# A change to a kernel

A Trainium2 kernel in Tile for eight cores. Each change is traced through the code before it is run; then its result is given, and at the end why.

## The inputs

From the reference program:

~~~python
kernel_name = 'mk_conv_preact_d2_conv_nchw8_71512b'
_drawn_inputs = setup_float32
def setup_float32(seed: int = 0):
    np.random.seed(seed)
    _w = jnp.asarray
    def _rec_inputs():
        import jax
        import jax.numpy as jnp
        _gk = jax.random.key(0)
        x = -9.629e-05 + 1 * jax.random.normal(jax.random.fold_in(_gk, 1), (8, 8, 1024, 1024), jnp.float32)
        return x
    x = _rec_inputs()
    def _L0_conv_setup():
        import jax, jax.numpy as jnp
        import numpy as np
        import math
        B, C_IN, C_OUT = (32, 8, 8)
        H, W = (1024, 1024)
        KH, KW = (3, 3)
        STRIDE = 1
        PAD = 1
        key = jax.random.key(0)
        k1, k2, k3 = jax.random.split(key, 3)
        stdv = math.sqrt(1.0 / (C_IN * KH * KW))
        x = jax.random.normal(k1, (B, C_IN, H, W), dtype=jnp.float32)
        weight = jax.random.uniform(k2, (C_OUT, C_IN, KH, KW), dtype=jnp.float32, minval=-stdv, maxval=stdv)
        bias = jax.random.uniform(k3, (C_OUT,), dtype=jnp.float32, minval=-stdv, maxval=stdv)
        return {'input': x, 'weight': weight, 'bias': bias}
    _L0_conv_all = _L0_conv_setup()
    _L0_conv_in = {k: v for k, v in _L0_conv_all.items() if k in ('weight', 'bias', )}
    del _L0_conv_all
    def _L1_conv_setup():
        import jax, jax.numpy as jnp
        import numpy as np
        key = jax.random.key(0)
        k1, k2, k3 = jax.random.split(key, 3)
        x = jax.random.normal(k1, (16, 8, 1024, 1024), dtype=jnp.float32)
        weight = jax.random.normal(k2, (8, 8, 3, 3), dtype=jnp.float32) * 0.1
        bias = jax.random.normal(k3, (8,), dtype=jnp.float32) * 0.1
        return {'x': x, 'weight': weight, 'bias': bias}
    _L1_conv_all = _L1_conv_setup()
    _L1_conv_in = {k: v for k, v in _L1_conv_all.items() if k in ('weight', 'bias', )}
    del _L1_conv_all
    return {
        "x": x,
        "L0_conv_weight": _L0_conv_in["weight"],
        "L0_conv_bias": _L0_conv_in["bias"],
        "L1_conv_weight": _L1_conv_in["weight"],
        "L1_conv_bias": _L1_conv_in["bias"],
    }
def setup_float32(seed=0):
    import zlib
    import numpy as np
    out = dict(_drawn_inputs(seed))
    spreads = {}
    factors = {}
    for name, (base, spread) in spreads.items():
        noise = np.random.default_rng([zlib.crc32(name.encode()), seed]).standard_normal(out[name].shape)
        drawn = base * np.exp(spread * noise) if base else spread * noise
        out[name] = jnp.asarray(drawn.astype(out[name].dtype))
    for name, factor in factors.items():
        out[name] = (out[name] * factor).astype(out[name].dtype)
    return out
def setup_inputs():
    return {k: jnp.asarray(v).astype(jnp.bfloat16) for k, v in setup_float32(0).items()}
~~~

## The kernel

This version passes the check below.

~~~python
import numpy as np
import concourse.bass as bass
from concourse import mybir
from concourse.expressions import smax, smin
from concourse.libnrt import PhysicalAddress, get_dma_mask_from_physical, logical_to_physical_core_id
BF = mybir.dt.bfloat16
F32 = mybir.dt.float32
A = mybir.ActivationFunctionType
ALU = mybir.AluOpType
ET = mybir.EngineType
AX = mybir.AxisListType
NIMG = 8
C = 1024
CP = 1026
RING = 6
NORM = float(2 * 1024 * 1024)
PHYS = [[logical_to_physical_core_id(lg, nid, trn_type="TRN2") for lg in range(128)] for nid in range(2)]
GROUPS = [list(range(8))]
class Geo:
    def __init__(self, rows, nb, col):
        self.rows, self.nb, self.col = rows, nb, col
        self.off = 136 if rows == 146 else 116
        self.own = 8 if rows == 146 else 4
        self.order = list(range(1, nb - 1)) + [0, nb - 1]
        ng = rows // 16
        self.groups = []
        for g in [*range(1, ng), 0]:
            self.groups.append((16 * g, 16, self.pieces(16 * g, 16)))
        if rows % 16:
            self.groups.append((16 * ng, 4, self.pieces(16 * ng, 4)))
        else:
            self.groups.append(self.groups.pop(ng - 2))
        pos = {b: k for k, b in enumerate(self.order)}
        self.ready = [max(pos[b] for b, *_ in ps) for _, _, ps in self.groups]
    def pieces(self, r0, n):
        out, r = [], r0
        while r < r0 + n:
            last = r >= 12 * (self.nb - 1)
            b = self.nb - 1 if last else r // 12
            j = r - self.off if last else r % 12
            k = min(12 - j, r0 + n - r)
            out.append((b, j, k, r - r0))
            r += k
        return out
G8 = Geo(128, 11, 24)
G7 = Geo(146, 13, 0)
ACTPOS = (1, 3, 6, 8)
def geo(i):
    return G8 if i < 2 else G7
def input_shard_spec():
    return {}
def _tables():
    p = np.arange(128)
    row, ch = p // 8, p % 8
    grp = ch // 2
    onehot = (grp[:, None] == np.arange(4)[None, :]).astype(np.float32)
    core = np.zeros((8, 128, 56), np.float32)
    def own(idx, lo, up):
        j = row - idx
        return ((j >= lo) & (j < up)).astype(np.float32)[:, None] * onehot
    for pid in range(8):
        for g, w, last in ((G7, pid - 1, 6), (G8, pid, 7)):
            o = g.col
            m = np.ones((128, 4), np.float32)
            if w == 0:
                m[row < 2, 0] = 0
                m[row < 1, 2] = 0
            if w == last:
                m[row >= 14, 1] = 0
                m[row == 13, 3] = 0
            core[pid, :, o:o + 4] = m
            core[pid, :, o + 4:o + 8] = 1 - m
            if w < 0:
                continue
            hi = 12 if g is G8 or w == last else 10
            core[pid, :, o + 8:o + 12] = own(2, 0, 12) * ((g.nb - 1) * 1024 / NORM)
            core[pid, :, o + 12:o + 16] = own(2, g.own, hi) * (1024 / NORM)
            core[pid, :, o + 16:o + 20] = own(1, 0, 12) / NORM
            core[pid, :, o + 20:o + 24] = own(1, g.own, hi) / NORM
        core[pid, :, 48:52] = own(2, 0, 12) / NORM
        core[pid, :, 52:56] = own(2, 0, 12) * ((G8.nb - 1 - len(ACTPOS)) * 1024 / NORM)
    mask = np.zeros((128, 3, 14), np.float32)
    ident = np.zeros((128, 3, 112), np.float32)
    for kh in range(3):
        for o in range(14):
            mask[row - o == kh, kh, o] = 1
    for o in range(14):
        for c in range(8):
            ident[(row == o + 1) & (ch == c), 1, o * 8 + c] = 1
    shared = np.concatenate([mask.reshape(128, -1), ident.reshape(128, -1)], 1)
    sel = np.zeros((4, 128), np.float32)
    sel[grp, p] = 1
    rep = np.zeros((8, 128), np.float32)
    rep[ch, p] = 1
    return core, shared, sel, rep
def kernel(tc, ins, outs):
    nc = tc.nc
    x, out = ins["x"], outs[0]
    core_np, shared_np, sel_np, rep_np = _tables()
    bf = np.dtype(mybir.dt.np(BF))
    d_core = nc.inline_tensor(core_np, name="d_core")
    d_shared = nc.inline_tensor(shared_np.astype(bf), name="d_shared")
    d_sel = nc.inline_tensor(sel_np, name="d_sel")
    d_rep = nc.inline_tensor(rep_np.astype(bf), name="d_rep")
    pid = nc.sync.partition_id()
    base7 = nc.sync.snap(smax(pid - 1, 0) * 146)
    base8 = nc.sync.snap(pid * 128)
    from contextlib import ExitStack
    with ExitStack() as es:
        pool = es.enter_context(tc.sbuf_pool(name="big", bufs=1))
        small = es.enter_context(tc.sbuf_pool(name="small", bufs=2))
        psum = es.enter_context(tc.psum_pool(name="psum", bufs=3))
        psmall = es.enter_context(tc.psum_pool(name="psmall", bufs=2))
        es.enter_context(tc.manual_schedule(engines={ET.Pool, ET.SP, ET.PE, ET.Activation, ET.DVE}))
        X = [pool.tile([128, 13, CP], BF, name=f"x{q}") for q in range(2)]
        Y = [pool.tile([112, 13, CP], BF, name=f"y{q}") for q in range(2)]
        L = [pool.tile([128, 7, CP], BF, name=f"land{q}") for q in range(RING)]
        core = pool.tile([128, 56], F32, name="core")
        shared = pool.tile([128, 42 + 336], BF, name="shared")
        sel = pool.tile([4, 128], F32, name="sel")
        rep = pool.tile([8, 128], BF, name="rep")
        wc = [pool.tile([8, 73], BF, name=f"wc{q}") for q in range(2)]
        T = [pool.tile([128, 3, 112], BF, name="T0"), pool.tile([128, 3, 96], BF, name="T1")]
        rs_ = [pool.tile([128, 73], F32, name=f"rs{q}") for q in range(2)]
        eps = pool.tile([128, 1], F32, name="eps")
        junk = pool.tile([128, C], BF, name="junk")
        junk2 = pool.tile([128, C], BF, name="junk2")
        zero = pool.tile([128, 512], BF, name="zero")
        recv = [pool.tile([4, 8, 2], F32, name=f"recv{q}") for q in range(2)]
        dummy = pool.tile([128, 1], F32, name="dummy")
        nc.vector.memset(eps[:], 1e-5)
        nc.vector.memset(zero[:], 0.0)
        for q in range(2):
            nc.gpsimd.memset(X[q][:, G8.nb:13, :], 0.0)
        nc.scalar.dma_start(out=shared[:], in_=d_shared[:])
        nc.scalar.dma_start(out=rep[:], in_=d_rep[:])
        for q, nm in enumerate(("L0", "L1")):
            with nc.allow_non_contiguous_dma(reason="tiny weights"):
                nc.scalar.dma_start(out=wc[q][:, 0:72].rearrange("i (k o) -> i k o", o=8), in_=ins[f"{nm}_conv_weight"][:].rearrange("o i kh kw -> i (kh kw) o"))
                nc.scalar.dma_start(out=wc[q][:, 72:73], in_=ins[f"{nm}_conv_bias"][:].unsqueeze(1))
        nc.scalar.dma_start(out=core[:], in_=d_core[bass.ds(nc.scalar.partition_id(), 1)].rearrange("a p f -> (a p) f"))
        nc.scalar.dma_start(out=sel[:], in_=d_sel[:])
        nc.scalar.activation(dummy[:], eps[:], A.Sqrt)
        def load(i):
            g = geo(i)
            base = base8 if g is G8 else base7
            xt = X[i % 2]
            xv = x[i].rearrange("c r w -> r c w")
            def go():
                for b in g.order:
                    if b == 0:
                        nc.sync.dma_start(out=xt[16:128, 0, 1:1025], in_=xv[bass.ds(base, 14)])
                        nc.sync.dma_start(out=xt[0:16, 0, 1:1025], in_=xv[bass.ds(smax(base - 2, 0), 2)])
                    elif b == g.nb - 1:
                        nc.sync.dma_start(out=xt[0:112, b, 1:1025], in_=xv[bass.ds(base + (g.off - 2), 14)])
                        nc.sync.dma_start(out=xt[112:128, b, 1:1025], in_=xv[bass.ds(smin(base + (g.off + 12), 1022), 2)])
                    else:
                        nc.sync.dma_start(out=xt[:, b, 1:1025], in_=xv[bass.ds(base + (12 * b - 2), 16)])
            if i < 2:
                go()
            else:
                with tc.If(pid > 0):
                    go()
        load(0)
        load(1)
        masks = shared[:, 0:42].rearrange("p (k o) -> p k o", k=3)
        ident = shared[:, 42:378].rearrange("p (k m) -> p k m", k=3)
        def warm(n):
            ps = psum.tile([128, C], F32, name="ps", tag="conv")
            for _ in range(n):
                nc.tensor.matmul(ps[:, 0:512], lhsT=zero[:, 0:128], rhs=zero[:], start=True, stop=True)
        def spread(q):
            r = psmall.tile([128, 128], F32, name="r", tag="ps")
            nc.tensor.matmul(r[:, 0:73], lhsT=rep[:], rhs=wc[q][:], start=True, stop=True)
            nc.scalar.activation(rs_[q][:], r[:, 0:73], A.Identity)
        def build(q):
            no = 14 if q == 0 else 12
            t = T[q][:].rearrange("p k (o c) -> p k o c", c=8)
            tmp = small.tile([128, 3, no * 8], BF, name="tmp", tag="tmp", bufs=1)
            tv = tmp[:].rearrange("p k (o c) -> p k o c", c=8)
            for kh in range(3):
                mb = masks[:, kh, 0:no].unsqueeze(2).to_broadcast([128, no, 8])
                for kw in range(3):
                    rb = rs_[q][:, kh * 24 + kw * 8:kh * 24 + kw * 8 + 8].unsqueeze(1).to_broadcast([128, no, 8])
                    nc.gpsimd.tensor_tensor((t if kh == 0 else tv)[:, kw], mb, rb, ALU.mult)
                if kh:
                    nc.gpsimd.tensor_tensor(T[q][:], T[q][:], tmp[:], ALU.add)
        def bn_new():
            return small.tile([128, 13, 2, 6], F32, name="bn", tag="bn", bufs=2)
        def bn_block(i, bn, b):
            for h in range(2):
                nc.vector.bn_stats(bn[:, b, h, :], X[i % 2][:, b, 1 + 512 * h:513 + 512 * h])
        def bn_end(i, bn):
            nb = geo(i).nb
            ag = small.tile([128, 2, 2], F32, name="ag", tag="ag")
            nc.vector.bn_aggr(ag[:, 0, :], bn[:, 0:nb - 1].rearrange("p a b s -> p (a b s)"))
            nc.vector.bn_aggr(ag[:, 1, :], bn[:, nb - 1].rearrange("p b s -> p (b s)"))
            sq = small.tile([128, 2], F32, name="sq", tag="sq")
            nc.vector.tensor_tensor(sq[:], ag[:, :, 0], ag[:, :, 0], ALU.mult)
            nc.vector.tensor_tensor(ag[:, :, 1], ag[:, :, 1], sq[:], ALU.add)
            o = geo(i).col
            return [(ag[:, 0, :], o + 8), (ag[:, 1, :], o + 12)]
        nx = [0]
        def exchange(parts):
            pr = psmall.tile([128, 128], F32, name="pr", tag="ps")
            mine = small.tile([4, 2], F32, name="mine", tag="mine")
            k = parts[0][0].shape[0]
            for j, (ap, o) in enumerate(parts):
                nc.tensor.matmul(pr[0:4, 0:2], lhsT=core[0:k, o:o + 4], rhs=ap, start=j == 0, stop=j == len(parts) - 1)
            nc.vector.tensor_copy(mine[:], pr[0:4, 0:2])
            return send_stats(mine)
        def exchange_y(i, acc):
            g = geo(i)
            nb = g.nb
            pr = psmall.tile([128, 128], F32, name="pr", tag="ps")
            mine = small.tile([4, 2], F32, name="mine", tag="mine")
            prv = pr[0:4, 0:2 * nb].rearrange("p (b s) -> p b s", s=2)
            nc.tensor.matmul(prv[:, 0:nb - 1], lhsT=core[0:112, g.col + 16:g.col + 20], rhs=acc[:, 0:nb - 1, :], start=True, stop=True)
            nc.tensor.matmul(prv[:, nb - 1], lhsT=core[0:112, g.col + 20:g.col + 24], rhs=acc[:, nb - 1, :], start=True, stop=True)
            nc.vector.tensor_reduce(out=mine[:], in_=prv.rearrange("p b s -> p s b"), axis=AX.X, op=ALU.add)
            return send_stats(mine)
        def send_stats(mine):
            rv = recv[nx[0] % 2]
            nx[0] += 1
            with tc.collective(replica_groups=GROUPS, shared_outs=[rv[:]], sems=1, stream="st") as cc:
                inc = cc.remote_dma_broadcast_einops(rv[:], mine[:], remote_sem=cc.sems[0], repeat="R p f -> S p R f")
                cc.wait_inc(cc.sems[0], inc, acquire=[rv[:]])
            return rv
        def prep(i, rv, q):
            g = geo(i)
            kk, mm = (128, 112) if q == 0 else (112, 96)
            pb = psmall.tile([128, 128], F32, name="pb", tag="ps")
            nc.tensor.matmul(pb[:, 0:16], lhsT=sel[:], rhs=rv[:].rearrange("p r s -> p (r s)"), start=True, stop=True)
            dst = (X if q == 0 else Y)[i % 2]
            st = small.tile([128, 8], F32, name="st", tag="st", bufs=4)
            nc.vector.tensor_reduce(out=st[:, 0:2], in_=pb[:, 0:16].rearrange("p (r s) -> p s r", s=2), axis=AX.X, op=ALU.add)
            nc.vector.scalar_tensor_tensor(out=st[:, 2:3], in0=st[:, 0:1], scalar=st[:, 0:1], in1=st[:, 1:2], op0=ALU.mult, op1=ALU.subtract)
            nc.vector.tensor_scalar(st[:, 2:3], st[:, 2:3], -1.0, 0.0, ALU.mult, ALU.max)
            nc.scalar.activation(st[:, 3:4], st[:, 2:3], A.Sqrt, bias=eps[:])
            hl = small.tile([128, 2], BF, name="hl", tag="hl", bufs=4)
            nc.vector.tensor_copy(hl[:, 0:1], st[:, 0:1])
            nc.vector.tensor_copy(dst[0:kk, 0:g.nb, 0:CP:CP - 1], hl[0:kk, 0:1].unsqueeze(2).to_broadcast([kk, g.nb, 2]))
            nc.vector.tensor_tensor(hl[:, 1:2], st[:, 0:1], hl[:, 0:1], ALU.subtract)
            nc.vector.reciprocal(st[:, 4:5], st[:, 3:4])
            w = small.tile([128, 3, 112], BF, name="w", tag="w", bufs=4)
            for kw in range(3):
                nc.vector.scalar_tensor_tensor(out=w[0:kk, kw, 0:mm], in0=T[q][0:kk, kw], scalar=st[0:kk, 4:5], in1=ident[0:kk, kw, 0:mm], op0=ALU.mult, op1=ALU.add)
            nc.vector.tensor_tensor(st[:, 5:6], rs_[q][:, 72:73], st[:, 0:1], ALU.add)
            nc.vector.tensor_scalar(st[:, 6:8], core[:, g.col + 4 + 2 * q:g.col + 6 + 2 * q], hl[:, 0:1], None, ALU.mult)
            return dict(i=i, q=q, w=w, st=st, hl=hl, pb=pb, c=None)
        def prep_tail(P):
            i, q, w, st, hl, pb = P["i"], P["q"], P["w"], P["st"], P["hl"], P["pb"]
            g = geo(i)
            kk, mm = (128, 112) if q == 0 else (112, 96)
            dst = (X if q == 0 else Y)[i % 2]
            for j in range(6):
                kw, s = j // 2, j % 2
                nc.tensor.matmul(pb[0:mm, 32:33], lhsT=w[0:kk, kw, 0:mm], rhs=hl[0:kk, s:s + 1], start=j == 0, stop=j == 5)
            c = small.tile([112, 1], F32, name="c", tag="c", bufs=4)
            nc.vector.tensor_tensor(c[0:mm], st[0:mm, 5:6], pb[0:mm, 32:33], ALU.subtract)
            lo, up = (0, 16) if q == 0 else (0, 8)
            l = g.nb - 1
            m = g.col + 2 * q
            nc.vector.tensor_scalar(dst[lo:up, 0, :], dst[lo:up, 0, :], core[lo:up, m:m + 1], st[lo:up, 6:7], ALU.mult, ALU.add)
            nc.vector.tensor_scalar(dst[96:kk, l, :], dst[96:kk, l, :], core[96:kk, m + 1:m + 2], st[96:kk, 7:8], ALU.mult, ALU.add)
            P["c"] = c
        def conv(P, b):
            i, q, w = P["i"], P["q"], P["w"]
            src = (X if q == 0 else Y)[i % 2]
            kk, mm = (128, 112) if q == 0 else (112, 96)
            ps = psum.tile([128, C], F32, name="ps", tag="conv")
            for kw in range(3):
                for h in range(2):
                    nc.tensor.matmul(ps[0:mm, h * 512:h * 512 + 512], lhsT=w[0:kk, kw, 0:mm], rhs=src[0:kk, b, h * 512 + kw:h * 512 + kw + 512], start=kw == 0, stop=kw == 2)
            if P["c"] is None:
                prep_tail(P)
            return ps
        def c0blk(P, acc, b):
            ps = conv(P, b)
            yb = Y[P["i"] % 2][:, b, 1:1025]
            nc.scalar.activation(yb, ps[0:112], A.Identity, bias=P["c"][:], accum_out=acc[:, b, 0:1])
            nc.vector.scalar_tensor_tensor(out=junk[0:112], in0=yb, scalar=1.0, in1=yb, op0=ALU.mult, op1=ALU.mult, accum_out=acc[:, b, 1:2])
        def c1blk(P, b):
            ps = conv(P, b)
            nc.scalar.activation(Y[P["i"] % 2][0:96, b, 1:1025], ps[0:96], A.Identity, bias=P["c"][0:96])
        ns = [0]
        def step(i, grp, split=False):
            g = geo(i)
            r0, n, pieces = grp
            k = ns[0]
            ns[0] += 1
            land = L[k % RING]
            yt = Y[i % 2]
            with tc.collective(replica_groups=GROUPS, shared_outs=[land[:]], sems=2, stream=f"s{k % 4}") as cc:
                for arm in tc.SwitchCoreId([ET.Pool], n=256):
                    ph = PHYS[arm.node_id_4 & 1]
                    r = arm.logical % 8
                    root = arm.logical - r
                    tgt = PhysicalAddress.from_phys(ph[root])
                    if r == 0:
                        cc.wait_entry_barrier(synchronizes=[land[:]])
                        for q, (a, z) in enumerate(((0, 3), (3, 7))):
                            inc = sum(bin(get_dma_mask_from_physical(ph[root + s + 1], ph[root])).count("1") for s in range(a, z))
                            cc.wait_inc(cc.sems[q], inc, acquire=[land[:, a:z]])
                    else:
                        m = get_dma_mask_from_physical(arm.pa.phys, tgt.phys)
                        sem = cc.sems[0 if r <= 3 else 1].sem
                        pcs = [([yt[8 * j:8 * (j + c), b]], [bass.Dst(land[8 * d:8 * (d + c), r - 1], rid=tgt.rid, pnc=tgt.pnc, write_sem=sem)]) for b, j, c, d in pieces]
                        cc.remote_dma_fused([bass.RemoteDMATransfer(dma_engine_mask=m, pieces=pcs)])
            ov = out[i].rearrange("c r w -> r c w")
            def store(s):
                first = (s + 1 if g is G8 else s) * g.rows + r0
                rows = n if n == 16 or s == 6 else 2
                nc.sync.dma_start(out=ov[first:first + rows], in_=land[0:8 * rows, s, 1:1025])
            def local():
                if g is G8:
                    for b, j, c, d in pieces:
                        nc.sync.dma_start(out=ov[r0 + d:r0 + d + c], in_=yt[8 * j:8 * (j + c), b, 1:1025])
            with tc.If(pid == 0):
                local()
                for s in range(3 if split else 7):
                    store(s)
            if split:
                with tc.If(pid == 0):
                    for s in range(3, 7):
                        store(s)
        spread(0)
        warm(16)
        spread(1)
        bn = bn_new()
        accx = small.tile([128, 2, len(ACTPOS)], F32, name="accx", tag="accx", bufs=1)
        g = geo(0)
        for k, b in enumerate(g.order):
            if k in ACTPOS:
                j = ACTPOS.index(k)
                xb = X[0][:, b, 1:1025]
                nc.scalar.activation(junk2[:], xb, A.Identity, accum_out=accx[:, 0, j:j + 1])
                nc.scalar.activation(junk2[:], xb, A.Square, accum_out=accx[:, 1, j:j + 1])
            else:
                bn_block(0, bn, b)
        build(0)
        warm(12)
        ag = small.tile([128, 3, 2], F32, name="ag0", tag="ag0", bufs=1)
        bnp = small.tile([128, G8.nb, 12], F32, name="bnp", tag="bnp", bufs=1)
        dv = [b for k, b in enumerate(g.order[:-1]) if k not in ACTPOS]
        for j, b in enumerate(dv):
            nc.gpsimd.tensor_copy(bnp[:, j, :], bn[:, b].rearrange("p h s -> p (h s)"))
        nc.vector.tensor_reduce(out=ag[:, 2, :], in_=accx[:], axis=AX.X, op=ALU.add)
        nc.vector.bn_aggr(ag[:, 0, :], bnp[:, 0:len(dv)].rearrange("p a s -> p (a s)"))
        nc.vector.bn_aggr(ag[:, 1, :], bn[:, g.nb - 1].rearrange("p b s -> p (b s)"))
        sq = small.tile([128, 2], F32, name="sq", tag="sq")
        nc.vector.tensor_tensor(sq[:], ag[:, 0:2, 0], ag[:, 0:2, 0], ALU.mult)
        nc.vector.tensor_tensor(ag[:, 0:2, 1], ag[:, 0:2, 1], sq[:], ALU.add)
        rv = exchange([(ag[:, 0, :], 52), (ag[:, 1, :], g.col + 12), (ag[:, 2, :], 48)])
        bn1 = bn_new()
        o1 = list(geo(1).order)
        for _ in range(2):
            bn_block(1, bn1, o1.pop(0))
        warm(8)
        P0 = prep(0, rv, 0)
        warm(6)
        build(1)
        acc = small.tile([112, 13, 2], F32, name="acc", tag="acc")
        for k, b in enumerate(g.order):
            c0blk(P0, acc, b)
            if k in (2, 5, 8):
                bn_block(1, bn1, o1.pop(0))
        load(2)
        rv = exchange_y(0, acc)
        for _ in range(2):
            bn_block(1, bn1, o1.pop(0))
        warm(8)
        P1 = prep(0, rv, 1)
        warm(6)
        bnx = bn1
        left = o1
        for i in range(NIMG):
            g = geo(i)
            todo = list(zip(g.ready, g.groups))
            done = [0]
            more = i + 1 < NIMG
            def c1(n):
                for _ in range(n):
                    if done[0] == g.nb:
                        return
                    c1blk(P1, g.order[done[0]])
                    while todo and todo[0][0] <= done[0]:
                        step(i, todo.pop(0)[1], split=i == 0 and len(todo) == len(g.groups) - 1)
                    done[0] += 1
            if more:
                if i == 0:
                    c1(2)
                for b in left:
                    bn_block(i + 1, bnx, b)
                rv = exchange(bn_end(i + 1, bnx))
                c1(2)
                P0 = prep(i + 1, rv, 0)
                c1(1)
                acc = small.tile([112, 13, 2], F32, name="acc", tag="acc")
                gn = geo(i + 1)
                if i + 2 < NIMG:
                    bnx = bn_new()
                    left = list(geo(i + 2).order)
                else:
                    left = []
                n1 = g.nb - 4 - done[0]
                sent = 0
                for k, b in enumerate(gn.order):
                    c0blk(P0, acc, b)
                    if left:
                        bn_block(i + 2, bnx, left.pop(0))
                    want = (k + 1) * n1 // gn.nb
                    c1(want - sent)
                    sent = want
                if i + 3 < NIMG:
                    load(i + 3)
                rv = exchange_y(i + 1, acc)
                c1(3)
                P1n = prep(i + 1, rv, 1)
                c1(99)
                P1 = P1n
            else:
                c1(99)
~~~

## The check

Each version is built for the chip and then run in the instruction-level simulator with its race detector on. The run must end, and the outputs must be finite and agree with the reference within bounds. A version can fail by a data race, a semaphore race, a deadlock, NaN or inf, wrong values, a read of memory that it has not written, or a refusal by the build. The simulator fills memory that was never written with NaN and refuses most reads of bytes that still belong to an earlier tile. Tile gives a tile its slot at its first write; tiles of one tag take their slots in the order in which the code first writes them, while other ready work may be reordered; a deadlock over slots is found when the kernel is built.

## Change 1, to the kernel above

~~~diff
--- before.py
+++ after.py
@@ -130,17 +130,17 @@
         dummy = pool.tile([128, 1], F32, name="dummy")
         nc.vector.memset(eps[:], 1e-5)
         nc.vector.memset(zero[:], 0.0)
-        for q in range(2):
-            nc.gpsimd.memset(X[q][:, G8.nb:13, :], 0.0)
+        nc.scalar.activation(dummy[:], eps[:], A.Sqrt)
+        def weights(eng, q, nm):
+            with nc.allow_non_contiguous_dma(reason="tiny weights"):
+                eng.dma_start(out=wc[q][:, 0:72].rearrange("i (k o) -> i k o", o=8), in_=ins[f"{nm}_conv_weight"][:].rearrange("o i kh kw -> i (kh kw) o"))
+                eng.dma_start(out=wc[q][:, 72:73], in_=ins[f"{nm}_conv_bias"][:].unsqueeze(1))
+        nc.scalar.dma_start(out=rep[:], in_=d_rep[:])
+        weights(nc.scalar, 0, "L0")
         nc.scalar.dma_start(out=shared[:], in_=d_shared[:])
-        nc.scalar.dma_start(out=rep[:], in_=d_rep[:])
-        for q, nm in enumerate(("L0", "L1")):
-            with nc.allow_non_contiguous_dma(reason="tiny weights"):
-                nc.scalar.dma_start(out=wc[q][:, 0:72].rearrange("i (k o) -> i k o", o=8), in_=ins[f"{nm}_conv_weight"][:].rearrange("o i kh kw -> i (kh kw) o"))
-                nc.scalar.dma_start(out=wc[q][:, 72:73], in_=ins[f"{nm}_conv_bias"][:].unsqueeze(1))
-        nc.scalar.dma_start(out=core[:], in_=d_core[bass.ds(nc.scalar.partition_id(), 1)].rearrange("a p f -> (a p) f"))
-        nc.scalar.dma_start(out=sel[:], in_=d_sel[:])
-        nc.scalar.activation(dummy[:], eps[:], A.Sqrt)
+        weights(nc.gpsimd, 1, "L1")
+        nc.gpsimd.dma_start(out=core[:], in_=d_core[bass.ds(nc.gpsimd.partition_id(), 1)].rearrange("a p f -> (a p) f"))
+        nc.gpsimd.dma_start(out=sel[:], in_=d_sel[:])
         def load(i):
             g = geo(i)
             base = base8 if g is G8 else base7
@@ -187,9 +187,9 @@
                     nc.gpsimd.tensor_tensor(T[q][:], T[q][:], tmp[:], ALU.add)
         def bn_new():
             return small.tile([128, 13, 2, 6], F32, name="bn", tag="bn", bufs=2)
-        def bn_block(i, bn, b):
+        def bn_block(i, bn, b, slot=None):
             for h in range(2):
-                nc.vector.bn_stats(bn[:, b, h, :], X[i % 2][:, b, 1 + 512 * h:513 + 512 * h])
+                nc.vector.bn_stats(bn[:, b if slot is None else slot, h, :], X[i % 2][:, b, 1 + 512 * h:513 + 512 * h])
         def bn_end(i, bn):
             nb = geo(i).nb
             ag = small.tile([128, 2, 2], F32, name="ag", tag="ag")
@@ -284,14 +284,40 @@
             ps = conv(P, b)
             nc.scalar.activation(Y[P["i"] % 2][0:96, b, 1:1025], ps[0:96], A.Identity, bias=P["c"][0:96])
         ns = [0]
-        def step(i, grp, split=False):
-            g = geo(i)
+        pending = []
+        def arrivals(root, ph):
+            return sum(bin(get_dma_mask_from_physical(ph[root + s], ph[root])).count("1") for s in range(1, 8))
+        def stores(i, grp, land, split):
+            g = geo(i)
+            r0, n, pieces = grp
+            ov = out[i].rearrange("c r w -> r c w")
+            def full(s):
+                first = (s + 1 if g is G8 else s) * g.rows + r0
+                nc.sync.dma_start(out=ov[first:first + 16], in_=land[:, s, 1:1025])
+            def tail():
+                for r in range(2):
+                    rows = out[i][:, r0 + r:r0 + r + 6 * 146 + 1:146].rearrange("c s w -> s c w")
+                    nc.sync.dma_start(out=rows, in_=land[56 * r:56 * r + 56, 0, 1:1025])
+                nc.sync.dma_start(out=ov[1022:1024], in_=land[112:128, 0, 1:1025])
+            with tc.If(pid == 0):
+                if n == 16:
+                    for s in range(3 if split else 7):
+                        full(s)
+                else:
+                    tail()
+            if split:
+                with tc.If(pid == 0):
+                    for s in range(3, 7):
+                        full(s)
+        def step(i, grp, lag):
             r0, n, pieces = grp
             k = ns[0]
             ns[0] += 1
             land = L[k % RING]
             yt = Y[i % 2]
             with tc.collective(replica_groups=GROUPS, shared_outs=[land[:]], sems=2, stream=f"s{k % 4}") as cc:
+                pending.append((cc, i, grp, land))
+                due = [pending.pop(0) for _ in range(len(pending) - lag)]
                 for arm in tc.SwitchCoreId([ET.Pool], n=256):
                     ph = PHYS[arm.node_id_4 & 1]
                     r = arm.logical % 8
@@ -299,37 +325,36 @@
                     tgt = PhysicalAddress.from_phys(ph[root])
                     if r == 0:
                         cc.wait_entry_barrier(synchronizes=[land[:]])
-                        for q, (a, z) in enumerate(((0, 3), (3, 7))):
-                            inc = sum(bin(get_dma_mask_from_physical(ph[root + s + 1], ph[root])).count("1") for s in range(a, z))
-                            cc.wait_inc(cc.sems[q], inc, acquire=[land[:, a:z]])
+                        for c2, _, g2, l2 in due:
+                            c2.wait_inc(c2.sems[0], arrivals(root, ph), acquire=[l2[:]])
                     else:
                         m = get_dma_mask_from_physical(arm.pa.phys, tgt.phys)
-                        sem = cc.sems[0 if r <= 3 else 1].sem
-                        pcs = [([yt[8 * j:8 * (j + c), b]], [bass.Dst(land[8 * d:8 * (d + c), r - 1], rid=tgt.rid, pnc=tgt.pnc, write_sem=sem)]) for b, j, c, d in pieces]
-                        cc.remote_dma_fused([bass.RemoteDMATransfer(dma_engine_mask=m, pieces=pcs)])
-            ov = out[i].rearrange("c r w -> r c w")
-            def store(s):
-                first = (s + 1 if g is G8 else s) * g.rows + r0
-                rows = n if n == 16 or s == 6 else 2
-                nc.sync.dma_start(out=ov[first:first + rows], in_=land[0:8 * rows, s, 1:1025])
-            def local():
-                if g is G8:
+                        sem = cc.sems[0].sem
+                        if n == 16:
+                            moves = [(b, j, c, 8 * d, r - 1) for b, j, c, d in pieces]
+                        else:
+                            ((b, j, _, _),) = pieces
+                            moves = [(b, j + q, 1, 56 * q + 8 * (r - 1), 0) for q in range(2)]
+                            if r == 7:
+                                moves.append((b, j + 2, 2, 112, 0))
+                        pcs = [([yt[8 * j:8 * (j + c), b]], [bass.Dst(land[p:p + 8 * c, t], rid=tgt.rid, pnc=tgt.pnc, write_sem=sem)]) for b, j, c, p, t in moves]
+                        cc.remote_dma_fused([bass.RemoteDMATransfer(dma_engine_mask=m, pieces=pcs)], local_sem=cc.sems[1])
+                        cc.wait_inc(cc.sems[1], bin(m).count("1"), acquire_for_writing=[p[0][0] for p in pcs], block_collective=k >= 74)
+            if geo(i) is G8:
+                ov = out[i].rearrange("c r w -> r c w")
+                with tc.If(pid == 0):
                     for b, j, c, d in pieces:
                         nc.sync.dma_start(out=ov[r0 + d:r0 + d + c], in_=yt[8 * j:8 * (j + c), b, 1:1025])
-            with tc.If(pid == 0):
-                local()
-                for s in range(3 if split else 7):
-                    store(s)
-            if split:
-                with tc.If(pid == 0):
-                    for s in range(3, 7):
-                        store(s)
+            for _, i2, g2, l2 in due:
+                stores(i2, g2, l2, k == 0)
         spread(0)
         warm(16)
         spread(1)
+        build(0)
+        g = geo(0)
+        dv = [b for k, b in enumerate(g.order[:-1]) if k not in ACTPOS]
         bn = bn_new()
         accx = small.tile([128, 2, len(ACTPOS)], F32, name="accx", tag="accx", bufs=1)
-        g = geo(0)
         for k, b in enumerate(g.order):
             if k in ACTPOS:
                 j = ACTPOS.index(k)
@@ -337,87 +362,86 @@
                 nc.scalar.activation(junk2[:], xb, A.Identity, accum_out=accx[:, 0, j:j + 1])
                 nc.scalar.activation(junk2[:], xb, A.Square, accum_out=accx[:, 1, j:j + 1])
             else:
-                bn_block(0, bn, b)
-        build(0)
+                bn_block(0, bn, b, dv.index(b) if b in dv else None)
         warm(12)
         ag = small.tile([128, 3, 2], F32, name="ag0", tag="ag0", bufs=1)
-        bnp = small.tile([128, G8.nb, 12], F32, name="bnp", tag="bnp", bufs=1)
-        dv = [b for k, b in enumerate(g.order[:-1]) if k not in ACTPOS]
-        for j, b in enumerate(dv):
-            nc.gpsimd.tensor_copy(bnp[:, j, :], bn[:, b].rearrange("p h s -> p (h s)"))
+        nc.vector.bn_aggr(ag[:, 0, :], bn[:, 0:len(dv)].rearrange("p a b s -> p (a b s)"))
+        nc.vector.bn_aggr(ag[:, 1, :], bn[:, g.nb - 1].rearrange("p b s -> p (b s)"))
         nc.vector.tensor_reduce(out=ag[:, 2, :], in_=accx[:], axis=AX.X, op=ALU.add)
-        nc.vector.bn_aggr(ag[:, 0, :], bnp[:, 0:len(dv)].rearrange("p a s -> p (a s)"))
-        nc.vector.bn_aggr(ag[:, 1, :], bn[:, g.nb - 1].rearrange("p b s -> p (b s)"))
         sq = small.tile([128, 2], F32, name="sq", tag="sq")
         nc.vector.tensor_tensor(sq[:], ag[:, 0:2, 0], ag[:, 0:2, 0], ALU.mult)
         nc.vector.tensor_tensor(ag[:, 0:2, 1], ag[:, 0:2, 1], sq[:], ALU.add)
         rv = exchange([(ag[:, 0, :], 52), (ag[:, 1, :], g.col + 12), (ag[:, 2, :], 48)])
         bn1 = bn_new()
         o1 = list(geo(1).order)
-        for _ in range(2):
-            bn_block(1, bn1, o1.pop(0))
-        warm(8)
+        bn_block(1, bn1, o1.pop(0))
+        warm(3)
         P0 = prep(0, rv, 0)
-        warm(6)
+        warm(4)
         build(1)
+        for q in range(2):
+            nc.gpsimd.memset(X[q][:, G8.nb:13, :], 0.0)
         acc = small.tile([112, 13, 2], F32, name="acc", tag="acc")
         for k, b in enumerate(g.order):
             c0blk(P0, acc, b)
-            if k in (2, 5, 8):
+            if k in (1, 3, 5):
                 bn_block(1, bn1, o1.pop(0))
         load(2)
+        warm(8)
         rv = exchange_y(0, acc)
-        for _ in range(2):
-            bn_block(1, bn1, o1.pop(0))
-        warm(8)
+        bn_block(1, bn1, o1.pop(0))
+        warm(5)
         P1 = prep(0, rv, 1)
         warm(6)
-        bnx = bn1
-        left = o1
         for i in range(NIMG):
             g = geo(i)
             todo = list(zip(g.ready, g.groups))
             done = [0]
-            more = i + 1 < NIMG
             def c1(n):
                 for _ in range(n):
                     if done[0] == g.nb:
                         return
                     c1blk(P1, g.order[done[0]])
                     while todo and todo[0][0] <= done[0]:
-                        step(i, todo.pop(0)[1], split=i == 0 and len(todo) == len(g.groups) - 1)
+                        grp = todo.pop(0)[1]
+                        lag = 0 if ns[0] < 2 else 1 if ns[0] < 4 else 2
+                        step(i, grp, 0 if i == NIMG - 1 and not todo else lag)
                     done[0] += 1
-            if more:
-                if i == 0:
-                    c1(2)
-                for b in left:
-                    bn_block(i + 1, bnx, b)
-                rv = exchange(bn_end(i + 1, bnx))
+            if i == 0:
                 c1(2)
-                P0 = prep(i + 1, rv, 0)
+                for b in o1:
+                    bn_block(1, bn1, b)
+                rv = exchange(bn_end(1, bn1))
+                c1(2)
+                P0 = prep(1, rv, 0)
                 c1(1)
-                acc = small.tile([112, 13, 2], F32, name="acc", tag="acc")
-                gn = geo(i + 1)
-                if i + 2 < NIMG:
-                    bnx = bn_new()
-                    left = list(geo(i + 2).order)
-                else:
-                    left = []
-                n1 = g.nb - 4 - done[0]
-                sent = 0
-                for k, b in enumerate(gn.order):
-                    c0blk(P0, acc, b)
-                    if left:
-                        bn_block(i + 2, bnx, left.pop(0))
-                    want = (k + 1) * n1 // gn.nb
-                    c1(want - sent)
-                    sent = want
-                if i + 3 < NIMG:
-                    load(i + 3)
-                rv = exchange_y(i + 1, acc)
-                c1(3)
-                P1n = prep(i + 1, rv, 1)
+            if i + 1 == NIMG:
                 c1(99)
-                P1 = P1n
-            else:
-                c1(99)
+                break
+            acc = small.tile([112, 13, 2], F32, name="acc", tag="acc")
+            gn = geo(i + 1)
+            ahead = i + 2 < NIMG
+            left = list(geo(i + 2).order) if ahead else []
+            bnx = bn_new() if ahead else None
+            n1, sent = g.nb - 5 - done[0], 0
+            for k, b in enumerate(gn.order):
+                c0blk(P0, acc, b)
+                if left:
+                    bn_block(i + 2, bnx, left.pop(0))
+                want = (k + 1) * n1 // gn.nb
+                c1(want - sent)
+                sent = want
+            if i + 3 < NIMG:
+                load(i + 3)
+            rv = exchange_y(i + 1, acc)
+            for b in left:
+                bn_block(i + 2, bnx, b)
+            c1(2)
+            if ahead:
+                rx = exchange(bn_end(i + 2, bnx))
+            c1(2)
+            P1n = prep(i + 1, rv, 1)
+            if ahead:
+                P0 = prep(i + 2, rx, 0)
+            c1(99)
+            P1 = P1n
~~~

### Trace

1. Hunks in order.
   - Setup: the `X[q][:, G8.nb:13, :]` memset leaves the start. `weights(eng, q, nm)` loads `wc[0]` from ACT; `wc[1]`, `core` and `sel` now load from Pool.
   - `bn_block` gains `slot`, the first index of `bn`.
   - `step` splits: `pending`, `arrivals`, `stores`; `land` in L[k % 6], streams s0..s3, `cc.sems[0]` for arrivals, `cc.sems[1]` for local completion; new packing of the 4-row group.
   - Prologue: `build(0)` earlier, `bnp` removed, memset after `build(1)`, `warm` counts changed.
   - Loop: both exchanges run before either `prep`; `P0` for i+2 is made one iteration earlier. Tags to follow: ps, st, hl, w, c, bn, acc, mine; and the two `recv` tiles.

2. New DMAs. `core`, `sel` and `wc[1]` are plain SBUF loads without cast or transpose, which the Trainium skill on DMA allows from GpSimd. `core` uses `nc.gpsimd.partition_id()`, the register of the issuing engine. `wc[1]` is read by `spread(1)`, `core` by `exchange`, `sel` by `prep`, all later in the code under the same names. Pool issues these loads before `build(0)`, whose input `rs_[0]` comes from ACT's own loads. No cycle arises.

3. Does the late memset lose a zero or wipe a load? Images 0 and 1 use blocks 0..10. Blocks 11 and 12 are first used for image 2, through `load(2)`, `bn_block(2, ...)` and `prep(2, rx, 0)`. The memset stands before `load(2)` in the code, and both touch the same bytes of blocks 11 and 12 of one tile, so Tile orders the pair. Core 0 skips the load by `tc.If(pid > 0)` and reads the zeros. Closed.

4. Compact statistics. `g.order` is 1..9, 0, 10. Without positions 1, 3, 6, 8 and without the last, `dv` = [1, 3, 5, 6, 8, 0], so slots 0..5; block 10 is not in `dv` and keeps slot 10. `bn_aggr` reads `bn[:, 0:6]` and `bn[:, 10]`, all written. Weight column 52 uses `G8.nb - 1 - len(ACTPOS)` = 6 blocks, matching.

5. The lag by hand. G8 has 8 groups and G7 has 10: 2·8 + 6·10 = 76 steps, k = 0..75.
   - k=0, 1: lag 0, due is the step itself.
   - k=2: lag 1, one pending, none due. k=3: due 2.
   - k=4: pending 3, 4, lag 2, none due. k=5: due 3. From then on due is k−2.
   - k=75: `not todo` holds after the pop, lag 0, due 73, 74, 75. Every step is stored once. `split` is `k == 0`, whose due is step 0, a 16-row group, so `full(0..6)` is complete.

6. Can a ring slot be overwritten before its store? Slot k % 6 is taken again at k+6. Its wait and `stores` stand in step k+2, four steps earlier. `shared_outs=[land[:]]` names the slot to the collective of k+6, and the root calls `wait_entry_barrier(synchronizes=[land[:]])`. The store's read precedes it in code. Closed as far as the printed lines go; the protocol inside `tc.collective` is not printed.

7. Can increments of another collective meet a delayed wait? The stream is `s{k % 4}`, so a reuse of the stream is at k+4, while `c2.wait_inc(c2.sems[0], ...)` for k runs on the root's Pool inside k+2, before the root's entry to k+4. Steps k+1 and k+2 have other streams. The count: every sender names only `cc.sems[0].sem` and posts by mask `m`; `arrivals` sums the same masks over `ph[root + 1..7]`, the former 3 + 4 split joined. Whether the builder accepts a wait after its collective's `with` has closed is not printed.

8. Sender side. `local_sem=cc.sems[1]` is awaited for `bin(m).count("1")` with `acquire_for_writing` over exactly the source slices, full rows with both border columns. Later writers of those bytes are `c0blk` and `c1blk` two images on, the border copy in `prep` and the edge rows in `prep_tail`. All of them come later in code, so they order behind that acquisition. The last two steps set `block_collective`. The root arm has no local sender, so no wait lacks its increments there.

9. Tail packing. `pieces(144, 4)`: 144 ≥ 12·12, so b=12, j=144−136=8, k=4: exactly one tuple, so the unpacking works.
   - Sender r writes row q to `56*q + 8*(r-1)`: q=0 covers partitions 0..55, q=1 covers 56..111. Sender 7 adds source rows 10 and 11 to 112..127. No overlap, no hole.
   - Store: rows 144+r with step 146, seven of them, last 144+1+876 = 1021; stop 1022 is inside. Order s, c matches partition 8s + c.
   - Partitions 112..127 go to 1022..1023, which is 876+146 and 876+147. The reads name only slot 0 and all 128 partitions of it were written. Values are right.

10. Slots of `psmall` (two, tag ps). In the loop: `exchange_y` takes one `pr`, freed after its reduce; `exchange` takes one, freed after its copy; then `P1n` and `P0` each take `pb`, and these stay until their `prep_tail`. Does the next request starve? `c1(99)` uses the old P1, whose `c` exists. In the next iteration the first `c0blk` runs the tail of P0, and within its loop `n1` = 13−5−0 = 8 (6 for G8 at i=1... correction in the next step), so `c1` runs the tail of P1 before `exchange_y` asks for a slot.

11. Correction: i=1 has nb=11, so n1 = 11−5−0 = 6; i=0 has done=5, so n1 = 1, but there P1's tail already ran in `c1(2)`. At i=0, `prep(1)` holds one `pb`, and the first `c0blk` frees it. At i=7, `c1(99)` frees the last. Tags w, st, hl, c have four buffers against at most three live (old P1, P1n, new P0). `acc` and `bn` alternate over two, each consumed before its second successor is written.

12. Does early `prep(i+2, rx, 0)` touch a live X? It writes border columns of `X[i % 2]`; image i's `c0blk` finished an iteration earlier and image i+2 was loaded there. `load(i+3)` writes the other buffer after `c0blk(i+1)`. The two statistics land in `recv[a]` and `recv[1-a]`, because `nx` alternates; each is read by its `prep` before the next reuse. With `ahead` false at i=6, P0 for image 7 already exists from i=5.

13. Cross-engine order: warm calls move only on PE, and PSUM stays at 3·2 + 2 = 8 banks. SBUF shrinks by `bnp` (528 bytes). Added DVE work reads X blocks already loaded. Every engine follows code order, and each Pool wait of the root needs sends that precede it on the other cores, so no wait cycle appears.

14. Weighing: no printed line gives a fault. The riskiest access is the root's deferred read of `land`; `c2.wait_inc(c2.sems[0], arrivals(root, ph), acquire=[l2[:]])` before `stores`, with six ring slots and four streams against a lag of two, closes it. The remaining doubt is the unprinted collective code, where a semaphore race or a refusal could arise. The forecast is a pass.

Verdict before the run: it passes the check (chance of passing: 71 in 100).

### Result

The version passed the check.

## Why change 1 passed

A near version failed with a semaphore race:

~~~text
concourse.bass_interp.WorkerRaceCondition: Worker process crashed during simulation: 1 (exit code 1)
Worker 1 raised bass_rust.SemaphoreRace: SP (I-132562) waits for semaphore $103 collective_2_88 >= 48, which can be met by core 4 (I-527) (incremented it to 8), core 6 (I-523) (incremented it to 16), core 2 (I-536) (incremented it to 32), core 1 (I-534) (incremented it to 48) and also by core 1 (I-534) (incremented it to 48), core 7 (I-525) (incremented it to 56), core 5 (I-529) (incremented it to 64), core 3 (I-538) (incremented it to 80): on hardware the wait may pass after either.
~~~

From that version to this one:

~~~diff
--- before.py
+++ after.py
@@ -287,5 +287,5 @@
         pending = []
         def arrivals(root, ph):
-            return [sum(bin(get_dma_mask_from_physical(ph[root + s + 1], ph[root])).count("1") for s in range(a, z)) for a, z in ((0, 3), (3, 7))]
+            return sum(bin(get_dma_mask_from_physical(ph[root + s], ph[root])).count("1") for s in range(1, 8))
         def stores(i, grp, land, split):
             g = geo(i)
@@ -327,6 +327,5 @@
                         cc.wait_entry_barrier(synchronizes=[land[:]])
                         for c2, _, g2, l2 in due:
-                            for q, inc in enumerate(arrivals(root, ph)):
-                                c2.wait_inc(c2.sems[q], inc, acquire=[l2[:, 0:3] if q == 0 else l2[:, 3:7]] if g2[1] == 16 else [l2[:, 0]])
+                            c2.wait_inc(c2.sems[0], arrivals(root, ph), acquire=[l2[:]])
                     else:
                         m = get_dma_mask_from_physical(arm.pa.phys, tgt.phys)
~~~

The place most easily broken is the root's arrival wait. Every sender, of either group size, takes `sem = cc.sems[0].sem`, so all seven remote writes count on one semaphore in any order. `c2.wait_inc(c2.sems[0], arrivals(root, ph), acquire=[l2[:]])` asks for the sum over `range(1, 8)`. Only all seven increments make that total, so no subset can release the stores.

The near version had the same senders but kept the per-half list, asking `c2.sems[0]` only for cores 1 to 3. In its message the steps are 8 for cores 4, 6, 7 and 5, and 16 for cores 2, 1 and 3: 80 in all, of which cores 1 to 3 give 48. Cores 4, 6, 2 and 1 also reach 48, so SP could store rows core 3 had not delivered. That is the rule, from the message: a partial count on a semaphore shared by unordered writers can be met by the wrong ones. The parent kernel's split was safe because `sem = cc.sems[0 if r <= 3 else 1].sem` gave each half its own semaphore. The near version's second wait, on `c2.sems[1]`, had no remote writer left; likely it would have hung (not run).

A `wait_inc` without `block_collective` holds no engine; the later reads of `l2` wait, which is why SP is named.

On a chip. No chip run of this version is shown, and a pass in the simulator leaves that open.

The trace in hindsight. The forecast was right. Step 7 decided it: "every sender names only `cc.sems[0].sem`", and the total is the former 3 + 4 joined. False in step 7: the wait "runs on the root's Pool inside k+2"; it only declares a count, and the stores on SP wait. Step 13 repeats this with "each Pool wait of the root". The recounts of steps 4, 5, 9, 10 and 11 hold: six slots, 76 steps, last rows 1022 and 1023, n1 of 1, 6 and 8. Steps 6 and 7 rested partly on unprinted collective code; the pass settles in the simulator that a wait may be declared after its `with` has closed, and that ring reuse raises no race there.

To carry over. When a change merges arrival semaphores, check that the waited count is the sum over every sender that increments that semaphore, except those whose increments are ordered after the wait or after the increments it counts, because a partial count can be met by other, unordered senders.
